# A change to a kernel

A Trainium2 kernel in raw Bass. Each change is traced through the code before it is run; then its result is given, and at the end why.

## The inputs

From the reference program:

~~~python
kernel_name = 'mk_macaron_d2_jaxref_r4_6c9dce'
~~~

The reference program's inputs, by name, type and shape:

~~~text
L0_attn_x: float32 [2, 2048, 256]
L0_attn_W_in: float32 [256, 512]
L0_attn_conv_w: float32 [256, 1, 3]
L0_attn_W_B: float32 [256, 16]
L0_attn_W_C: float32 [256, 16]
L0_attn_W_delta: float32 [256, 256]
L0_attn_delta_base: float32 [256]
L0_attn_W_tau: float32 [256, 256]
L0_attn_A_log: float32 [256, 16]
L0_attn_W_out: float32 [256, 256]
L0_ffn_w_gate: float32 [704, 256]
L0_ffn_w_up: float32 [704, 256]
L0_ffn_w_down: float32 [256, 704]
L1_attn_W_qkv: float32 [256, 3072]
L1_attn_W_o1: float32 [1024, 256]
L1_attn_W_o2: float32 [256, 256]
L1_attn_gamma: float32 [256]
L1_ffn_Wg: float32 [256, 16]
L1_ffn_bg: float32 [16]
L1_ffn_W1: float32 [16, 256, 1024]
L1_ffn_b1: float32 [16, 1024]
L1_ffn_W2: float32 [16, 1024, 256]
L1_ffn_b2: float32 [16, 256]
~~~

## The kernel

This version passes the check below. Parts that the changes do not touch are left out, as marked.

~~~python
from contextlib import ExitStack
import numpy as np
import concourse.bass as bass
from concourse import mybir
F32 = mybir.dt.float32
BF16 = mybir.dt.bfloat16
F16 = mybir.dt.float16
I32 = mybir.dt.int32
U32 = mybir.dt.uint32
ALU = mybir.AluOpType
ACT = mybir.ActivationFunctionType
AX = mybir.AxisListType
P = 128
D = 256
KD = D // P
BATCH, SEQ = 2, 2048
TOK = BATCH * SEQ
NT = TOK // P
GRP = 512
NG = TOK // GRP
# ... lines 21 to 27 left out
        self.eng, self.sem, self.base, self.n = eng, sem, 0, 0
    def start(self, base):
        self.base, self.n = base, 0
# ... lines 31 to 49 left out
    for sem in sems:
# ... lines 51 to 55 left out
def wait_apart(eng, sem, value, met):
    value = eng.to_reg(value)
    eng.wait_ge(*met)
    eng.wait_ge(sem, value)
def rows(t, size=D):
    return bass.ds(t * size, size)
# ... lines 62 to 74 left out
def norm_stats(nc, ctx, name):
    sb = lambda n, s: ctx.enter_context(nc.sbuf_tensor(f"{name}_{n}", s, F32))
    sem = lambda n: nc.alloc_semaphore(name=f"{name}_{n}")
# ... lines 78 to 82 left out
def norm_vector(nc, dve, X, n, tiles=(0, NT)):
# ... lines 84 to 87 left out
    with dve.Fori(first // 4, end // 4) as k:
        for u in range(4):
            t = k * 4 + u
            dve.bn_stats(n["stats"][:, bass.ds(t * 6, 6)], X[:, rows(t)]).then_inc(n["stats_done"], 1)
# ... lines 92 to 131 left out
def ffn_weights(nc, ident, wg_dram, wu_dram, wd_dram, parked):
    sizes = [min(P, FFN - r * P) for r in range(FT)]
    with ExitStack() as ctx:
        sb = lambda n, s: ctx.enter_context(nc.sbuf_tensor(n, s, F32))
        sem = lambda n: nc.alloc_semaphore(name=n)
# ... lines 137 to 143 left out
        turned = [ctx.enter_context(nc.psum_tensor(f"w_turned{i}", [P, 1024], F32)) for i in range(2)]
        loaded, quant, turn, copied, chain, stored, cleared = map(
# ... lines 146 to 170 left out
        def _(dve):
            c = Chain(dve, chain)
# ... lines 173 to 182 left out
        def _(pe):
            for j, (n, kind, r, size, width, at) in enumerate(jobs):
# ... lines 185 to 187 left out
                for c in range(-(-width // P)):
                    cols = min(P, width - c * P)
                    first = (n % 2) * FULL + at + c * P
                    last = pe.transpose(turned[j % 2][0:cols, c * P:c * P + size], wq[0:size, first:first + cols],
# ... lines 192 to 194 left out
        def _(act):
            act.wait_ge(cleared, 1)
            for j, (n, kind, r, size, width, at) in enumerate(jobs):
                act.wait_ge(turn, j + 1)
                for c in range(-(-width // P)):
                    cols = min(P, width - c * P)
                    if kind == "gu":
                        w, rt = divmod(r, FT)
                        dst = wguT[0:cols, c * 2 * FFN + w * FFN + rt * P:c * 2 * FFN + w * FFN + rt * P + size]
                    else:
                        dst = wdT[0:cols, c * D + r * P:c * D + (r + 1) * P]
                    last = act.copy(dst, turned[j % 2][0:cols, c * P:c * P + size])
# ... lines 207 to 216 left out
def ffn(nc, X, ident, parked, name):
    HALF = FFN // 2
    BOTH = FFN + D
    NB, NH = BOTH // QB, FFN // QB
    with ExitStack() as ctx:
        sb = lambda n, s: ctx.enter_context(nc.sbuf_tensor(f"{name}_{n}", s, F32))
        ps = lambda n: ctx.enter_context(nc.psum_tensor(f"{name}_{n}", [P, 512], F32))
        sem = lambda n: nc.alloc_semaphore(name=f"{name}_{n}")
# ... lines 225 to 235 left out
        xn_ready, rounded, xq_ready, hq_ready, x_turned, xT_ready, gate_ready, up_ready, silu_ready, h_taken, \
            h_turned, hT_ready, out_ready, added, chain = map(sem, (
                "xn_ready", "rounded", "xq_ready", "hq_ready", "x_turned", "xT_ready", "gate_ready", "up_ready",
                "silu_ready", "h_taken", "h_turned", "hT_ready", "out_ready", "added", "chain"))
# ... lines 240 to 247 left out
        def _(dve):
            norm_vector(nc, dve, X, norm)
            c = Chain(dve, chain)
            def slot(t, b, has_x, has_h):
                if has_x:
                    dve.tensor_scalar(src[:, FFN:], X[:, rows(t + 2)], norm["mean"][:, bass.ds(t + 2, 1)],
                                      norm["rstd"][:, bass.ds(t + 2, 1)], ALU.subtract, ALU.mult)\
                        .then_inc(xn_ready, 1)
                if has_h:
                    dve.wait_ge(up_ready, t + 1)
                    dve.wait_ge(silu_ready, t + 1)
                    for i in range(2):
                        cols = slice(i * HALF, (i + 1) * HALF)
                        dve.tensor_tensor(src[:, cols], silu[:, cols], up_ps[i][:, 0:HALF], ALU.mult)\
# ... lines 262 to 278 left out
            def add_back(t):
                dve.wait_ge(out_ready, t + 1)
                dve.scalar_tensor_tensor(out=X[:, rows(t)], in0=out_ps[:, 0:D], scalar=0.5,
                                         in1=X[:, rows(t)], op0=ALU.mult, op1=ALU.add).then_inc(added, 1)
# ... lines 283 to 285 left out
            dve.wait_ge(added, NT)
# ... lines 287 to 300 left out
        def _(pe):
            def slot(t, b, has_x, has_h):
# ... lines 303 to 323 left out
                if has_h:
                    wait_unless_first(pe, added, t)
# ... lines 326 to 330 left out
                    last.then_inc(out_ready, 1)
# ... lines 332 to 341 left out
        def _(act):
            norm_scalar(nc, act, norm)
            def slot(t, b, has_x, has_h):
                if has_x:
                    act.wait_ge(x_turned, t + 3)
                    wait_unless_first(act, up_ready, t + 1)
                    act.copy(xqT[:, b * D:(b + 1) * D], xT_ps[:, 0:D]).then_inc(xT_ready, 1)
# ... lines 349 to 352 left out
                if has_h:
                    act.wait_ge(h_turned, t + 1)
                    wait_unless_first(act, out_ready, t)
                    act.copy(hqT[:, 0:3 * P], hT_ps[0][:, 0:3 * P]).then_inc(hT_ready, 1)
                    rest = FFN - 5 * P
                    act.copy(hqT[:, 3 * P:5 * P], hT_ps[1][:, 0:2 * P])
                    act.copy(hqT[0:rest, 5 * P:6 * P], hT_ps[1][0:rest, 2 * P:3 * P]).then_inc(hT_ready, 1)
# ... lines 360 to 378 left out
S_N = 16
CHUNKS = SEQ // GRP
EPS_BAR = 1e-6
def mamba(nc, X, ident, dram, name="mix"):
    with ExitStack() as outer:
        keep = lambda n, s, dt=F32: outer.enter_context(nc.sbuf_tensor(f"{name}_{n}", s, dt))
        val = keep("val", [P, KD * TOK])
        gate = keep("gate", [P, KD * TOK])
        u = keep("u", [P, KD * TOK])
# ... lines 388 to 391 left out
        with ExitStack() as ctx:
            BC = ctx.enter_context(nc.sbuf_tensor(name + "_BC", [2 * S_N, TOK], F32))
            mamba_delta(nc, dram, val, u, BC, A, w_out, name + "_dt")
            mamba_scan(nc, X, ident, val, gate, u, BC, A, w_out, mean, rstd, name + "_scan")
def mamba_project(nc, X, ident, dram, val, gate, mean, rstd, name):
    with ExitStack() as ctx:
        sb = lambda n, s: ctx.enter_context(nc.sbuf_tensor(f"{name}_{n}", s, F32))
        ps = lambda n: ctx.enter_context(nc.psum_tensor(f"{name}_{n}", [P, 512], F32))
        sem = lambda n: nc.alloc_semaphore(name=f"{name}_{n}")
# ... lines 401 to 406 left out
        w_loaded, xn_ready, x_turned, xT_ready, z_ready, z_taken, kept = map(
# ... lines 408 to 414 left out
        def _(dve):
# ... lines 416 to 418 left out
            def normed(g, b):
                if not (isinstance(g, int) and g < 2):
                    dve.wait_ge(x_turned, g - 1)
                for j in range(GT):
                    t = g * GT + j
                    last = dve.tensor_scalar(xn[:, (b * GT + j) * D:(b * GT + j + 1) * D], X[:, rows(t)],
                                             norm["mean"][:, bass.ds(t, 1)], norm["rstd"][:, bass.ds(t, 1)],
# ... lines 426 to 455 left out
        def _(act):
            norm_scalar(nc, act, norm)
            def first(g, b):
# ... lines 459 to 461 left out
                for c in range(KD):
                    last = act.copy(xT[:, (b * KD + c) * GRP:(b * KD + c + 1) * GRP], xT_ps[c][:, :])
                last.then_inc(xT_ready, 1)
            def second(g, b):
                act.wait_ge(z_ready, g + 1)
                for m in range(KD):
                    act.copy(val[:, bass.ds(g * GRP + m * TOK, GRP)], z_ps[m][:, :])
                for m in range(KD):
                    last = act.activation(gate[:, bass.ds(g * GRP + m * TOK, GRP)], z_ps[KD + m][:, :], ACT.Silu)
# ... lines 471 to 473 left out
def mamba_delta(nc, dram, val, u, BC, A, w_out, name):
    with ExitStack() as ctx:
        sb = lambda n, s: ctx.enter_context(nc.sbuf_tensor(f"{name}_{n}", s, F32))
        ps = lambda n: ctx.enter_context(nc.psum_tensor(f"{name}_{n}", [P, 512], F32))
        sem = lambda n: nc.alloc_semaphore(name=f"{name}_{n}")
# ... lines 479 to 490 left out
        w_loaded, conv_chain, conv_done, u_ready, proj_ready, comb_ready, tau_ready, e_ready, one_ready, \
            ln_ready, dt_chain, delta_ready, a_ready, a_exp, dt_mag, series_step, series_ready, du_ready = map(sem, (
# ... lines 493 to 510 left out
        def _(dve):
# ... lines 512 to 514 left out
            for i, (m, b) in enumerate(PIECES):
                o = m * TOK + b * SEQ
# ... lines 517 to 528 left out
            with dve.Fori(0, NG // 2) as k:
                for b in range(2):
# ... lines 531 to 547 left out
                    for m in range(KD):
                        cols = slice(m * GRP, (m + 1) * GRP)
                        dve.scalar_tensor_tensor(out=val[:, bass.ds(g * GRP + m * TOK, GRP)],
                                                 in0=half(tau, b)[:, cols], scalar=0.0, in1=lb[:, cols],
                                                 op0=ALU.max, op1=ALU.add).then_inc(delta_ready, 1)
            dve.wait_ge(delta_ready, (NG + 2) * KD)
        @block.gpsimd
        def _(pool):
            pool.wait_ge(w_loaded, LOADS * 16)
            with pool.Fori(0, NG // 2) as k:
                for b in range(2):
                    g = k * 2 + b
                    wait_apart(pool, e_ready, PRIMED + g + 1, (w_loaded, LOADS * 16))
                    pool.tensor_scalar(half(mag, b), half(e, b), -0.5, 1.0, ALU.mult, ALU.add).then_inc(series_step, 1)
                    pool.wait_ge(series_step, g + 1)
                    pool.tensor_tensor(half(mag, b), half(mag, b), half(e, b), ALU.mult).then_inc(series_ready, 1)
                    for m in range(KD):
                        at = bass.ds(g * GRP + m * TOK, GRP)
                        wait_apart(pool, delta_ready, (g + 2) * KD + m + 1, (w_loaded, LOADS * 16))
                        pool.tensor_tensor(u[:, at], u[:, at], val[:, at], ALU.mult).then_inc(du_ready, 1)
            pool.wait_ge(du_ready, NG * KD)
        @block.tensor
        def _(pe):
            pe.wait_ge(w_loaded, LOADS * 16)
            with pe.Fori(0, NG) as g:
                pe.wait_ge(u_ready, len(PIECES))
                pe.wait_ge(comb_ready, PRIMED + g)
                x = [u[:, bass.ds(g * GRP + c * TOK, GRP)] for c in range(KD)]
                for c in range(KD):
                    pe.matmul(bc_ps[0:2 * S_N, :], w_bc[:, c * 2 * S_N:(c + 1) * 2 * S_N], x[c],
                              start=(c == 0), stop=(c == KD - 1))
                for m in range(KD):
                    for c in range(KD):
                        last = pe.matmul(comb_ps[m][:, :], w_delta[:, c * D + m * P:c * D + (m + 1) * P], x[c],
                                         start=(c == 0), stop=(c == KD - 1))
                last.then_inc(proj_ready, 1)
                pe.wait_ge(comb_ready, PRIMED + g + 1)
                pe.wait_ge(e_ready, PRIMED + g)
                for m in range(KD):
                    for c in range(KD):
                        last = pe.matmul(tau_ps[m][:, :], w_tau[:, c * D + m * P:c * D + (m + 1) * P],
                                         comb[:, c * GRP:(c + 1) * GRP], start=(c == 0), stop=(c == KD - 1))
                last.then_inc(tau_ready, 1)
        @block.scalar
        def _(act):
            prime(act, comb_ready, e_ready)
            act.wait_ge(w_loaded, LOADS * 16)
            act.activation(A[:, :], a_log[:, :], ACT.Exp).then_inc(a_exp, 1)
            for i, (m, b) in enumerate(PIECES):
                act.wait_ge(conv_done, i + 1)
                piece = u[:, m * TOK + b * SEQ:m * TOK + (b + 1) * SEQ]
                act.activation(piece, piece, ACT.Silu).then_inc(u_ready, 1)
            with act.Fori(0, NG // 2) as k:
                for b in range(2):
                    g = k * 2 + b
                    act.wait_ge(proj_ready, g + 1)
                    act.copy(BC[:, bass.ds(g * GRP, GRP)], bc_ps[0:2 * S_N, :])
                    for m in range(KD):
                        last = act.activation(comb[:, m * GRP:(m + 1) * GRP], comb_ps[m][:, :], ACT.Identity,
                                              bias=base[:, m:m + 1])
                    last.then_inc(comb_ready, 1)
                    act.wait_ge(tau_ready, g + 1)
                    act.wait_ge(delta_ready, (g + 1) * KD)
                    for m in range(KD):
                        cols = slice(m * GRP, (m + 1) * GRP)
                        act.copy(half(tau, b)[:, cols], tau_ps[m][:, :])
                        last = act.activation(half(mag, b)[:, cols], tau_ps[m][:, :], ACT.Abs)
                    last.then_inc(dt_mag, 1)
                    act.wait_ge(dt_mag, g + 1)
                    act.activation(half(e, b), half(mag, b), ACT.Exp, scale=-1.0).then_inc(e_ready, 1)
                    act.wait_ge(one_ready, g + 1)
                    act.activation(half(ln, b), half(one_e, b), ACT.Ln).then_inc(ln_ready, 1)
def mamba_scan(nc, X, ident, delta, gate, du, BC, A, w_out, mean, rstd, name):
    W = KD * GRP
    AHEAD = 2
    with ExitStack() as ctx:
        sb = lambda n, s: ctx.enter_context(nc.sbuf_tensor(f"{name}_{n}", s, F32))
        ps = lambda n: ctx.enter_context(nc.psum_tensor(f"{name}_{n}", [P, 512], F32))
        sem = lambda n: nc.alloc_semaphore(name=f"{name}_{n}")
        state, carry = sb("state", [P, KD * S_N]), sb("carry", [P, NG])
# ... lines 628 to 633 stand in the diff
        xn = sb("xn", [P, D])
# ... lines 635 to 644 stand in the diff
        def turns(eng, body):
            with eng.Fori(0, NG - 1) as g:
                body(g, False)
            body(NG - 1, True)
        @block.gpsimd
        def _(pool):
            prime(pool, *[input_ready] * AHEAD)
            c = Chain(pool, pool_chain)
# ... lines 653 to 659 stand in the diff
                    c.n += 1
                    c.link(pool.tensor_tensor(cols(tanh, b, 1), cols(tanh, b, 1), cols(den, b, 0), ALU.mult))
                    pool.wait_ge(inverse_ready, unit + 1)
                    both = lambda ap: ap.rearrange("p (m t) -> p m t", m=KD)
                    one = inv[:, b * GRP:(b + 1) * GRP].unsqueeze(1).to_broadcast([P, KD, GRP])
                    c.link(pool.tensor_tensor(both(cols(tanh, b)), both(cols(tanh, b)), one, ALU.mult))
                    pool.wait_ge(factors, unit + 1)
                    pool.tensor_tensor(cols(dub, b), cols(dub, b), cols(tanh, b), ALU.mult).then_inc(input_ready, 1)
            turns(pool, body)
        @block.scalar
        def _(act):
            act.wait_ge(set_up, 1)
            def body(g, last):
                x = [delta[:, bass.ds(g * GRP + m * TOK, GRP)] for m in range(KD)]
                for n in range(S_N):
                    b, unit = n % 2, g * S_N + n
                    a = lambda m, t: t[:, m * S_N + n:m * S_N + n + 1]
                    wait_apart(act, input_ready, unit + AHEAD - 1, (set_up, 1))
                    for m in range(KD):
                        act.activation(cols(den, b, m), x[m], ACT.Identity, scale=a(m, A), bias=eps[:, 0:1])
                    for m in range(KD):
                        act.activation(cols(tanh, b, m), x[m], ACT.Tanh, scale=a(m, half_A))
                    wait_apart(act, scanned, (unit + AHEAD - 1) * KD, (set_up, 1))
# ... lines 683 to 688 stand in the diff
            prime(dve, *[scanned] * (AHEAD * KD), *[hc_ready] * AHEAD, yg_ready, added)
            dve.memset(eps[:, :], EPS_BAR)
            dve.memset(state[:, :], 0.0)
            c = Chain(dve, chain)
            c.link(dve.memset(carry[:, :], 1.0))
            c.link(dve.memset(carry[:, :].rearrange("p (b c) -> p b c", b=BATCH)[:, :, 0:1], 0.0))
            dve.tensor_scalar(half_A[:, :], A[:, :], 0.5, None, ALU.mult).then_inc(set_up, 1)
            dve.wait_ge(set_up, 1)
            def make_input(g, n):
                b, unit = n % 2, g * S_N + n
                dve.wait_ge(bars_ready, unit + 1)
                one = inv[:, b * GRP:(b + 1) * GRP]
                dve.wait_ge(input_ready, unit + AHEAD - 1)
                dve.tensor_tensor(one, cols(den, b, 0), cols(den, b, 1), ALU.mult).then_inc(pair_ready, 1)
                dve.scalar_tensor_tensor(out=cols(tanh, b), in0=cols(a_bar, b), scalar=1.0,
                                         in1=cols(tanh, b), op0=ALU.add, op1=ALU.mult).then_inc(expm1_ready, 1)
                dve.wait_ge(pair_ready, unit + 1)
# ... lines 706 to 715 stand in the diff
                dve.wait_ge(hc_ready, unit + AHEAD)
                for m in range(KD):
                    at = m * S_N + n
                    dve.tensor_tensor_scan(cols(hs, 0, m), cols(a_bar, b, m), cols(dub, b, m),
                                           state[:, at:at + 1], ALU.mult, ALU.add).then_inc(scanned, 1)
                dve.wait_ge(c_ready, unit + 1)
                if n >= 2:
                    dve.wait_ge(summed, unit - 1)
                dve.wait_ge(scanned, (unit + AHEAD + 1) * KD)
                for m in range(KD):
                    at = m * S_N + n
                    dve.tensor_copy(state[:, at:at + 1], hs[:, (m + 1) * GRP - 1:(m + 1) * GRP])
                    done = dve.tensor_tensor(cols(hc, b, m), cols(hs, 0, m), c_ps[b][:, :], ALU.mult)
                done.then_inc(hc_ready, 1)
            def add_out(g):
                dve.wait_ge(out_ready, g + 1)
                for j in range(GT):
                    t = g * GT + j
                    dve.wait_ge(added, PRIMED + t)
                    dve.tensor_scalar(xn[:, :], X[:, rows(t)], mean[:, bass.ds(t, 1)],
                                      rstd[:, bass.ds(t, 1)], ALU.subtract, ALU.mult).then_inc(xn_chain, 1)
                    dve.wait_ge(xn_chain, t * 2 + 1)
                    dve.tensor_tensor(xn[:, :], xn[:, :], X[:, rows(t)], ALU.add).then_inc(xn_chain, 1)
                    dve.wait_ge(xn_chain, t * 2 + 2)
                    dve.tensor_tensor(X[:, rows(t)], xn[:, :], out_ps[j // 2][:, (j % 2) * D:(j % 2 + 1) * D],
                                      ALU.add).then_inc(added, 1)
            def body(g, last, out_of_before):
                c.start(2 + g)
                dve.wait_ge(hc_ready, g * S_N + AHEAD)
                c.link(dve.tensor_scalar(state[:, :], state[:, :], carry[:, bass.ds(g, 1)], None, ALU.mult))
                for n in range(S_N):
                    if n + 1 < S_N:
                        make_input(g, n + 1)
                    elif not last:
                        make_input(g + 1, 0)
                    recur(g, n)
                    if n == 1 and out_of_before:
                        add_out(g - 1)
                dve.wait_ge(summed, (g + 1) * S_N)
                for m in range(KD):
                    done = dve.tensor_tensor(cols(yg, 0, m), y_ps[m][:, :],
                                             gate[:, bass.ds(g * GRP + m * TOK, GRP)], ALU.mult)
                done.then_inc(yg_ready, 1)
            make_input(0, 0)
            body(0, False, False)
            with dve.Fori(1, NG - 1) as g:
                body(g, False, True)
            body(NG - 1, True, True)
            add_out(NG - 1)
            dve.wait_ge(added, PRIMED + NT)
        @block.tensor
        def _(pe):
            select = lambda n: ident[0:2 * S_N, n:n + 1].to_broadcast([2 * S_N, P])
            def spread_b(g, n):
                pe.matmul(b_ps[n % 2][:, :], select(n), BC[:, bass.ds(g * GRP, GRP)], start=True, stop=True)\
                    .then_inc(b_ready, 1)
            def spread_c(g, n):
                pe.matmul(c_ps[n % 2][:, :], select(S_N + n), BC[:, bass.ds(g * GRP, GRP)], start=True, stop=True)\
                    .then_inc(c_ready, 1)
            def body(g, last):
                pe.wait_ge(yg_ready, PRIMED + g)
                for n in range(S_N):
# ... lines 778 to 783 stand in the diff
                    for m in range(KD):
                        done = pe.matmul(y_ps[m][:, :], ident[:, :], cols(hc, n % 2, m),
                                         start=(n == 0), stop=(n == S_N - 1))
                    done.then_inc(summed, 1)
                    if ahead:
                        wait_apart(pe, hc_ready, unit + AHEAD + 1, (set_up, 1))
                        spread_c(*ahead)
                pe.wait_ge(yg_ready, PRIMED + g + 1)
                pe.wait_ge(added, PRIMED + g * GT)
                for j in range(GT):
                    for c in range(KD):
                        done = pe.matmul(out_ps[j // 2][:, (j % 2) * D:(j % 2 + 1) * D],
                                         yg[:, c * GRP + j * P:c * GRP + (j + 1) * P],
                                         w_out[:, c * D:(c + 1) * D], start=(c == 0), stop=(c == KD - 1))
                done.then_inc(out_ready, 1)
            for n in range(AHEAD):
                spread_b(0, n)
                spread_c(0, n)
            turns(pe, body)
EXPERTS, HID = 16, 1024
CAP = TOK // EXPERTS
CT = CAP // P
HT = HID // P
OUTSIDE = 1 << 20
def moe(nc, X, ident, dram, name):
    slots_in = nc.dram_tensor(f"{name}_slots_in", (TOK, D), F32, kind="Internal").ap()
    slots_out = nc.dram_tensor(f"{name}_slots_out", (TOK, D), F32, kind="Internal").ap()
    with ExitStack() as outer:
        keep = lambda n, s, dt=F32: outer.enter_context(nc.sbuf_tensor(f"{name}_{n}", s, dt))
        ksem = lambda n: nc.alloc_semaphore(name=f"{name}_{n}")
        wide = keep("wide", [P, NT * D])
        weight = keep("weight", [P, NT])
        put, get = keep("put", [P, NT], U32), keep("get", [P, NT], U32)
        w1, w2 = keep("w1", [P, 2 * KD * HID]), keep("w2", [P, 2 * HT * D])
        b1, b2 = keep("b1", [P, 2 * HT]), keep("b2", [P, 2 * D])
        w_loaded = [ksem("w_loaded0"), ksem("w_loaded1")]
        def load_expert(sp, e, b):
            sp.dma_start(w1[:, b * KD * HID:(b + 1) * KD * HID].rearrange("p (c n) -> p c n", c=KD),
                         dram["W1"][bass.ds(e, 1)].rearrange("e (c p) n -> p (e c) n", p=P)).then_inc(w_loaded[b], 16)
            sp.dma_start(w2[:, b * HT * D:(b + 1) * HT * D].rearrange("p (c n) -> p c n", c=HT),
                         dram["W2"][bass.ds(e, 1)].rearrange("e (c p) n -> p (e c) n", p=P)).then_inc(w_loaded[b], 16)
            sp.dma_start(b1[:, b * HT:(b + 1) * HT], dram["b1"][bass.ds(e, 1)].rearrange("e (c p) -> p (e c)", p=P),
                         allow_slow_non_contiguous=True).then_inc(w_loaded[b], 16)
            sp.dma_start(b2[:, b * D:(b + 1) * D], dram["b2"][bass.ds(e, 1)].to_broadcast([P, D]))\
                .then_inc(w_loaded[b], 16)
        moe_route(nc, X, ident, dram, wide, weight, put, get, slots_in, load_expert, name + "_route")
        moe_experts(nc, ident, w1, w2, b1, b2, w_loaded, load_expert, slots_in, slots_out, name + "_exp")
        moe_combine(nc, X, wide, weight, get, slots_out, name + "_comb")
def moe_route(nc, X, ident, dram, wide, weight, put, get, slots_in, load_expert, name):
    NE = NT * EXPERTS
    with ExitStack() as ctx:
        sb = lambda n, s, dt=F32: ctx.enter_context(nc.sbuf_tensor(f"{name}_{n}", s, dt))
        ps = lambda n: ctx.enter_context(nc.psum_tensor(f"{name}_{n}", [P, 512], F32))
        sem = lambda n: nc.alloc_semaphore(name=f"{name}_{n}")
        norm = norm_stats(nc, ctx, name)
        wg, bg = sb("wg", [P, KD * EXPERTS]), sb("bg", [P, EXPERTS])
        zero = sb("zero", [P, D])
        xs, xT = sb("xs", [P, 2 * D]), sb("xT", [P, 2 * D])
        logits, exps = sb("logits", [P, NE]), sb("exps", [P, NE])
        best, total = sb("best", [P, NT]), sb("total", [P, NT])
        is_best, expert_of = sb("is_best", [P, NE]), sb("expert_of", [P, NT])
        number = sb("number", [P, NE])
        onehot, onehot16 = sb("onehot", [P, NE]), sb("onehot16", [P, NE], BF16)
        before, ones = sb("before", [P, P], BF16), sb("ones", [P, P], BF16)
        carry, tile_sum, run = sb("carry", [P, NE]), sb("tile_sum", [P, NE]), sb("run", [P, NE])
        place = sb("place", [P, NT])
        kept, lost = sb("kept", [P, NT]), sb("lost", [P, NT])
        xT_ps = [ps("xT0"), ps("xT1")]
        logit_ps = [ps("logit0"), ps("logit1")]
        place_ps, sum_ps = ps("place_ps"), ps("sum_ps")
        w_loaded, zero_set, zeroed, made, xn_ready, xs_ready, x_turned, xT_ready, logit_ready, logit_taken, \
            chain, shifted, exp_ready, hot_ready, placed, put_ready, sent = map(sem, (
                "w_loaded", "zero_set", "zeroed", "made", "xn_ready", "xs_ready", "x_turned", "xT_ready",
                "logit_ready", "logit_taken", "chain", "shifted", "exp_ready", "hot_ready", "placed",
                "put_ready", "sent"))
        te = lambda ap: ap.rearrange("p (t e) -> p t e", e=EXPERTS)
        block = ctx.enter_context(nc.Block())
        @block.sync
        def _(sp):
            sp.dma_start(wg[:, :].rearrange("p (c e) -> p c e", c=KD),
# ... lines 864 to 873 left out
        def _(pool):
# ... lines 875 to 883 left out
            for t in range(NT):
                pool.indirect_dma_start(slots_in, bass.IndirectOffsetOnAxis(ap=put[:, t:t + 1], axis=0),
                                        wide[:, t * D:(t + 1) * D], None,
                                        bounds_check=TOK - 1, oob_is_err=False).then_inc(sent, 16)
            pool.wait_ge(sent, NT * 16)
        @block.vector
        def _(dve):
            prime(dve, logit_taken)
            norm_vector(nc, dve, X, norm)
            with dve.Fori(0, NT // 4) as k:
                for u in range(4):
                    t = k * 4 + u
                    dve.tensor_scalar(wide[:, rows(t)], X[:, rows(t)], norm["mean"][:, bass.ds(t, 1)],
                                      norm["rstd"][:, bass.ds(t, 1)], ALU.subtract, ALU.mult).then_inc(xn_ready, 1)
            dve.wait_ge(w_loaded, 2 * 16)
            with dve.Fori(0, NT // 2) as k:
                for b in range(2):
                    t = k * 2 + b
                    dve.wait_ge(logit_ready, PRIMED + t + 1)
                    dve.tensor_tensor(logits[:, bass.ds(t * EXPERTS, EXPERTS)], logit_ps[b][:, 0:EXPERTS],
                                      bg[:, :], ALU.add).then_inc(logit_taken, 1)
            dve.wait_ge(logit_taken, PRIMED + NT)
            c = Chain(dve, chain)
# ... lines 907 to 934 left out
            c.link(dve.tensor_scalar(get[:, :], place[:, :], float(TOK - 1), None, ALU.min))
# ... lines 936 to 963 left out
        def _(act):
            norm_scalar(nc, act, norm)
            def first(t, b):
# ... lines 967 to 969 left out
                act.copy(xs[:, b * D:(b + 1) * D], wide[:, rows(t)]).then_inc(xs_ready, 1)
            def second(t, b):
# ... lines 972 to 974 left out
                act.copy(xT[:, b * D:(b + 1) * D], xT_ps[b][:, 0:D]).then_inc(xT_ready, 1)
# ... lines 976 to 978 left out
def moe_experts(nc, ident, w1, w2, b1, b2, w_loaded, load_expert, slots_in, slots_out, name):
    with ExitStack() as ctx:
        sb = lambda n, s: ctx.enter_context(nc.sbuf_tensor(f"{name}_{n}", s, F32))
        ps = lambda n: ctx.enter_context(nc.psum_tensor(f"{name}_{n}", [P, 512], F32))
        sem = lambda n: nc.alloc_semaphore(name=f"{name}_{n}")
# ... lines 984 to 991 left out
        x_turned, xT_ready, h_ready, relu_ready, y_ready, y_taken = map(sem, (
            "x_turned", "xT_ready", "h_ready", "relu_ready", "y_ready", "y_taken"))
        block = ctx.enter_context(nc.Block())
        def load_x(sp, e, b):
            sp.dma_start(x[:, b * CT * D:(b + 1) * CT * D].rearrange("p (s d) -> p s d", d=D),
                         slots_in[bass.ds(e * CAP, CAP), :].rearrange("(s p) d -> p s d", p=P))\
# ... lines 998 to 1010 left out
        def _(pool):
            with pool.Fori(0, EXPERTS // 2) as k:
                for b in range(2):
                    e = k * 2 + b
                    pool.wait_ge(y_taken, PRIMED + e + 1)
                    pool.dma_start(slots_out[bass.ds(e * CAP, CAP), :].rearrange("(s p) d -> p s d", p=P),
# ... lines 1017 to 1065 left out
        def _(act):
            prime(act, xT_ready)
            def take_x(e):
                act.wait_ge(x_turned, e + 1)
                act.wait_ge(h_ready, PRIMED + e * HT)
                act.copy(xT[:, :], xT_ps[:, :]).then_inc(xT_ready, 1)
# ... lines 1072 to 1101 left out
def moe_combine(nc, X, wide, weight, get, slots_out, name):
    PARTS = 4
    with ExitStack() as ctx:
        fetched = [nc.alloc_semaphore(name=f"{name}_fetched{i}") for i in range(PARTS)]
        added = nc.alloc_semaphore(name=f"{name}_added")
        block = ctx.enter_context(nc.Block())
        @block.gpsimd
        def _(pool):
            for t in range(NT):
                pool.indirect_dma_start(wide[:, t * D:(t + 1) * D], None, slots_out,
                                        bass.IndirectOffsetOnAxis(ap=get[:, t:t + 1], axis=0))\
                    .then_inc(fetched[t * PARTS // NT], 16)
        @block.vector
        def _(dve):
            for i in range(PARTS):
                dve.wait_ge(fetched[i], NT // PARTS * 16)
                with dve.Fori(i * NT // PARTS, (i + 1) * NT // PARTS) as t:
                    dve.scalar_tensor_tensor(out=X[:, rows(t)], in0=wide[:, rows(t)], scalar=weight[:, bass.ds(t, 1)],
                                             in1=X[:, rows(t)], op0=ALU.mult, op1=ALU.add).then_inc(added, 1)
            dve.wait_ge(added, NT)
HEADS, HEAD = 16, 64
PAIR = 2 * HEAD
# ... lines 1124 to 1139 left out
def attention(nc, X, ident, dram, rope, name="att"):
    with ExitStack() as outer:
        keep = lambda n, s, dt=F32: outer.enter_context(nc.sbuf_tensor(f"{name}_{n}", s, dt))
        unit, per_unit, soft = keep("unit", [P, 3]), keep("per_unit", [P, 3]), keep("soft", [P, 1])
        attention_units(nc, ident, dram, unit, per_unit, soft, name + "_units")
        for b in range(BATCH):
            with ExitStack() as ctx:
                acc = ctx.enter_context(nc.sbuf_tensor(f"{name}_acc{b}", [P, QT * D], F32))
                with ExitStack() as inner:
# ... lines 1149 to 1151 left out
                    attention_heads(nc, ident, dram, rope, xh, xl, unit, per_unit, soft, acc, f"{name}_b{b}")
                attention_out(nc, X, ident, dram, acc, b, f"{name}_out{b}")
def attention_units(nc, ident, dram, unit, per_unit, soft, name):
    with ExitStack() as ctx:
        sb = lambda n, s: ctx.enter_context(nc.sbuf_tensor(f"{name}_{n}", s, F32))
        ps = lambda n: ctx.enter_context(nc.psum_tensor(f"{name}_{n}", [P, 512], F32))
        sem = lambda n: nc.alloc_semaphore(name=f"{name}_{n}")
# ... lines 1159 to 1163 left out
        peaks_ready, turned, diagonal_ready, spread, chain = map(
            sem, ("peaks_ready", "turned", "diagonal_ready", "spread", "chain"))
# ... lines 1166 to 1172 left out
        def _(dve):
            k = Chain(dve, chain)
# ... lines 1175 to 1189 left out
            k.link(dve.tensor_copy(unit[:, :], spread_ps[:, 0:3]))
            k.link(dve.reciprocal(per_unit[:, :], unit[:, :]))
            k.link(dve.tensor_tensor(soft[:, :], unit[:, 0:1], unit[:, 1:2], ALU.mult))
# ... lines 1193 to 1199 left out
def attention_norm(nc, X, ident, xh, xl, batch, name):
    T0 = batch * QT
    with ExitStack() as ctx:
        sb = lambda n, s: ctx.enter_context(nc.sbuf_tensor(f"{name}_{n}", s, F32))
        ps = lambda n: ctx.enter_context(nc.psum_tensor(f"{name}_{n}", [P, 512], F32))
        sem = lambda n: nc.alloc_semaphore(name=f"{name}_{n}")
# ... lines 1206 to 1208 left out
        xn_ready, x_turned, xh_ready, xl_ready = map(sem, ("xn_ready", "x_turned", "xh_ready", "xl_ready"))
# ... lines 1210 to 1242 left out
        def _(act):
            norm_scalar(nc, act, norm, (T0, T0 + QT))
            for t in range(QT):
                act.wait_ge(x_turned, t + 1)
                for c in range(KD):
                    last = act.copy(xh[:, c * SEQ + t * P:c * SEQ + (t + 1) * P], xT_ps[t % 2][:, c * P:(c + 1) * P])
# ... lines 1249 to 1267 left out
    earlier = [SIDE[u] for u in sorted(SIDE) if u < v and exists(SIDE[u])]
# ... lines 1269 to 1280 left out
def attention_heads(nc, ident, dram, rope, xh, xl, unit, per_unit, soft, acc, name):
    with ExitStack() as ctx:
        sb = lambda n, s, dt=F32: ctx.enter_context(nc.sbuf_tensor(f"{name}_{n}", s, dt))
        ps = lambda n, w=512: ctx.enter_context(nc.psum_tensor(f"{name}_{n}", [P, w], F32))
        sem = lambda n: nc.alloc_semaphore(name=f"{name}_{n}")
# ... lines 1286 to 1312 left out
        masks, w_step, w_split, qk_projected, raw_ready, rope_step, roped, v_projected, v_high, v_ready, scored, \
            found, maxed, expd, p_turned, high_ready, low_ready, p_done, part_taken, chain, lows, shares, shared, \
            joined, \
            join_step, normed, h_turned, hT_ready, o_ready, added = map(sem, (
                "masks", "w_step", "w_split", "qk_projected", "raw_ready", "rope_step", "roped", "v_projected",
                "v_high", "v_ready", "scored", "found", "maxed", "expd", "p_turned", "high_ready", "low_ready",
                "p_done", "part_taken", "chain", "lows", "shares", "shared", "joined", "join_step", "normed", "h_turned",
                "hT_ready", "o_ready", "added"))
# ... lines 1321 to 1352 left out
        def _(sp):
            def turn(t, b, _, kind):
# ... lines 1355 to 1357 left out
                for w in range(3):
                    sp.dma_start(w_pair[:, w * KD * PAIR:(w + 1) * KD * PAIR].rearrange("p (c n) -> p c n", c=KD),
                                 dram["W_qkv"][:, bass.ds((t + 1) * PAIR + w * INNER, PAIR)]
# ... lines 1361 to 1370 left out
                sp.dma_start(wo[:, (1 - b) * D:(2 - b) * D], dram["W_o1"][bass.ds((t + 1) * PAIR, PAIR), :])\
# ... lines 1372 to 1456 left out
        def _(pe):
# ... lines 1458 to 1470 left out
            def side(t, b, loads, job, before, bank):
# ... lines 1472 to 1479 left out
                elif what == "out":
                    pe.wait_ge(added, out_count(t, i + 1))
                elif what == "v of the turn before":
                    wait_unless_first(pe, v_ready, v_count(t, 0))
                elif what == "out of the turn before":
                    pe.wait_ge(added, out_count(t, 0))
                what, i = job
                if what == "qk":
# ... lines 1488 to 1490 left out
                    for c in range(KD):
                        tokens = slice(c * SEQ + i % CH * GRP, c * SEQ + (i % CH + 1) * GRP)
                        cols = slice((w * KD + c) * PAIR, (w * KD + c + 1) * PAIR)
                        pe.matmul(side_ps[:, :], wh[:, cols], xh[:, tokens], start=(c == 0), stop=False)
                        pe.matmul(side_ps[:, :], wh[:, cols], xl[:, tokens], start=False, stop=False)
                        last = pe.matmul(side_ps[:, :], wl[:, cols], xh[:, tokens], start=False, stop=(c == KD - 1))
                    last.then_inc(qk_projected, 1)
                elif what == "v":
                    for j in range(GT):
                        out = side_ps[:, j * P:(j + 1) * P]
                        for c in range(KD):
                            tokens = slice(c * SEQ + (i * GT + j) * P, c * SEQ + (i * GT + j + 1) * P)
                            cols = slice((2 * KD + c) * PAIR, (2 * KD + c + 1) * PAIR)
                            pe.matmul(out, xh[:, tokens], wh[:, cols], start=(c == 0), stop=False)
                            pe.matmul(out, xh[:, tokens], wl[:, cols], start=False, stop=False)
                            last = pe.matmul(out, xl[:, tokens], wh[:, cols], start=False, stop=(c == KD - 1))
# ... lines 1507 to 1571 left out
        def _(act):
# ... lines 1573 to 1585 left out
            def side(t, b, side_ps, what, i):
                if what == "qk":
# ... lines 1588 to 1590 left out
                    act.copy(raw[:, r * GRP:(r + 1) * GRP], side_ps[:, :]).then_inc(raw_ready, 1)
                elif what == "v":
# ... lines 1593 to 1596 left out
                    act.copy(vh[:, at:at + GRP], side_ps[:, :]).then_inc(v_high, 1)
                elif what == "turn":
                    act.wait_ge(h_turned, turn_count(t, i + 1))
                    act.wait_ge(o_ready, out_count(t, 2 * (i - 1) if i >= 2 else 0))
                    act.copy(headsT[:, i % 2 * GRP:(i % 2 + 1) * GRP], side_ps[:, :]).then_inc(hT_ready, 1)
            def high_part(t, m):
                wait_unless_first(act, p_done, piece(t, m - 1))
                for c in range(banks_of(m)):
# ... lines 1605 to 1607 left out
                    act.copy(prob_high[:, at:at + width], turn_ps[c][:, 0:width]).then_inc(high_ready, 3 - banks_of(m))
# ... lines 1609 to 1617 left out
        def _(dve):
            dve.memset(acc[:, :], 0.0).then_inc(added, PRIMED)
            dve.wait_ge(tables, 32)
            c, cr = Chain(dve, chain), Chain(dve, rope_step)
# ... lines 1622 to 1645 left out
            def side(t, b, side_ps, what, i):
# ... lines 1647 to 1651 left out
                elif what == "out":
                    dve.wait_ge(o_ready, out_count(t, i + 1))
                    dve.wait_ge(added, out_count(t, 0))
                    at = slice(i * 2 * D, (i + 1) * 2 * D)
                    dve.tensor_tensor(acc[:, at], acc[:, at], side_ps[:, :], ALU.add).then_inc(added, 1)
# ... lines 1657 to 1688 left out
            def join_sums(t, h, group):
# ... lines 1690 to 1695 left out
                else:
                    dve.wait_ge(chain, n * STEPS + A_STEPS + (3, 4, 5, 6)[group - 1])
# ... lines 1698 to 1705 left out
                elif group == 3:
                    steps = (dve.tensor_scalar(inv[:, :], inv[:, :], unit[:, 2:3], None, ALU.mult),)
# ... lines 1708 to 1711 left out
                for step in steps:
                    step.then_inc(chain, 1)
            in_turns(dve, turn)
            dve.wait_ge(added, out_count(PAIRS, OUT_JOBS))
def attention_out(nc, X, ident, dram, acc, batch, name):
    T0 = batch * QT
    with ExitStack() as ctx:
        sb = lambda n, s: ctx.enter_context(nc.sbuf_tensor(f"{name}_{n}", s, F32))
        ps = lambda n: ctx.enter_context(nc.psum_tensor(f"{name}_{n}", [P, 512], F32))
        sem = lambda n: nc.alloc_semaphore(name=f"{name}_{n}")
# ... lines 1722 to 1727 left out
        w_loaded, r_ready, r_turned, rT_ready, y_ready, y_taken, stats_ready, mv_ready, std_ready, chain, added, shift_ready, \
            y_normed, y_scaled = map(sem, ("w_loaded", "r_ready", "r_turned", "rT_ready", "y_ready", "y_taken", "stats_ready", "mv_ready",
                  "std_ready", "chain", "added", "shift_ready", "y_normed", "y_scaled"))
# ... lines 1731 to 1738 left out
        def _(act):
# ... lines 1740 to 1743 left out
            def second(t, b):
# ... lines 1745 to 1747 left out
                act.copy(rT[:, b * D:(b + 1) * D], rT_ps[b][:, 0:D]).then_inc(rT_ready, 1)
# ... lines 1749 to 1777 left out
        def _(dve):
            prime(dve, y_taken)
            dve.memset(eps[:, :], LN_EPS)
            with dve.Fori(0, QT // 2) as k:
                for b in range(2):
                    t = k * 2 + b
                    dve.wait_ge(y_ready, PRIMED + t + 1)
                    dve.bn_stats(stats[:, bass.ds(t * 6, 6)], y_ps[b][:, 0:D]).then_inc(stats_ready, 1)
# ... lines 1786 to 1789 left out
            c = Chain(dve, chain)
# ... lines 1791 to 1806 left out
            for g in range(steps + 1):
# ... lines 1808 to 1812 left out
                if g >= 1:
                    dve.wait_ge(y_scaled, g)
                    at = slice((T0 + (g - 1) * GT) * D, (T0 + g * GT) * D)
                    dve.tensor_tensor(X[:, at], X[:, at], y[:, (g - 1) * GT * D:g * GT * D], ALU.add)\
                        .then_inc(added, 1)
            dve.wait_ge(added, steps)
def macaron(nc, dram, rope, out):
    with ExitStack() as ctx:
        keep = lambda n, s: ctx.enter_context(nc.sbuf_tensor(n, s, F32))
# ... lines 1822 to 1853 left out
~~~

## The check

Each version is built for the chip and then run in the instruction-level simulator with its race detector on. The run must end, and the outputs must be finite and agree with the reference within bounds. A version can fail by a data race, a semaphore race, a deadlock, NaN or inf, wrong values, a read of memory that it has not written, or a refusal by the build. The simulator fills memory that was never written with NaN and refuses most reads of bytes that still belong to an earlier tile.

## Change 1, to the kernel above

~~~diff
--- before.py
+++ after.py
@@ -628,6 +628,7 @@
         eps = sb("eps_bar", [P, 1])
         half_A = sb("half_A", [P, KD * S_N])
         a_bar, tanh, den = (sb(n, [P, AHEAD * W]) for n in ("a_bar", "tanh", "den"))
+        b_row = sb("b_row", [P, AHEAD * GRP])
         dub, inv = sb("dub", [P, AHEAD * W]), sb("inv", [P, AHEAD * GRP])
         hs, hc = sb("h", [P, W]), sb("hc", [P, AHEAD * W])
         yg = sb("yg", [P, W])
@@ -635,10 +636,10 @@
         b_ps, c_ps = [ps("b0"), ps("b1")], [ps("c0"), ps("c1")]
         y_ps, out_ps = [ps("y0"), ps("y1")], [ps("o0"), ps("o1")]
         set_up, b_ready, c_ready, bars_ready, pair_ready, factors, input_ready, scanned, hc_ready, summed, \
-            yg_ready, out_ready, added, chain, xn_chain, pool_chain, expm1_ready, inverse_ready = map(sem, (
+            yg_ready, out_ready, added, chain, xn_chain, pool_chain, expm1_ready, inverse_ready, b_copied = map(sem, (
                 "set_up", "b_ready", "c_ready", "bars_ready", "pair_ready", "factors", "input_ready", "scanned",
                 "hc_ready", "summed", "yg_ready", "out_ready", "added", "chain", "xn_chain", "pool_chain",
-                "expm1_ready", "inverse_ready"))
+                "expm1_ready", "inverse_ready", "b_copied"))
         block = ctx.enter_context(nc.Block())
         cols = lambda buf, b, m=None: (buf[:, b * W:(b + 1) * W] if m is None
                                        else buf[:, b * W + m * GRP:b * W + (m + 1) * GRP])
@@ -653,7 +654,12 @@
             def body(g, last):
                 for n in range(S_N):
                     b, unit = n % 2, g * S_N + n
-                    c.start(unit * 3)
+                    c.start(unit * 4)
+                    pool.wait_ge(b_copied, unit + 1)
+                    wait_apart(pool, scanned, (unit + AHEAD - 1) * KD, (set_up, 1))
+                    pool.tensor_tensor(cols(dub, b, 1), du[:, bass.ds(g * GRP + TOK, GRP)],
+                                       b_row[:, b * GRP:(b + 1) * GRP], ALU.mult).then_inc(pool_chain, 1)
+                    c.n += 1
                     pool.wait_ge(expm1_ready, unit + 1)
                     pool.tensor_tensor(cols(tanh, b, 0), cols(tanh, b, 0), cols(den, b, 1), ALU.mult)\
                         .then_inc(pool_chain, 1)
@@ -683,6 +689,8 @@
                     for m in range(KD):
                         done = act.activation(cols(a_bar, b, m), x[m], ACT.Exp, scale=a(m, A))
                     done.then_inc(bars_ready, 1)
+                    act.wait_ge(b_ready, unit + 1)
+                    act.copy(b_row[:, b * GRP:(b + 1) * GRP], b_ps[b][:, :]).then_inc(b_copied, 1)
             turns(act, body)
         @block.vector
         def _(dve):
@@ -706,10 +714,8 @@
                 dve.reciprocal(one, one).then_inc(inverse_ready, 1)
                 dve.wait_ge(b_ready, unit + 1)
                 dve.wait_ge(scanned, (unit + AHEAD - 1) * KD)
-                for m in range(KD):
-                    done = dve.tensor_tensor(cols(dub, b, m), du[:, bass.ds(g * GRP + m * TOK, GRP)],
-                                             b_ps[b][:, :], ALU.mult)
-                done.then_inc(factors, 1)
+                dve.tensor_tensor(cols(dub, b, 0), du[:, bass.ds(g * GRP, GRP)], b_ps[b][:, :], ALU.mult)\
+                    .then_inc(factors, 1)
             def recur(g, n):
                 b, unit = n % 2, g * S_N + n
                 dve.wait_ge(input_ready, unit + AHEAD + 1)
@@ -778,6 +784,7 @@
                     unit = g * S_N + n
                     ahead = (g, n + AHEAD) if n + AHEAD < S_N else None if last else (g + 1, n + AHEAD - S_N)
                     if ahead:
+                        pe.wait_ge(b_copied, unit + 1)
                         wait_apart(pe, factors, unit + 1, (set_up, 1))
                         spread_b(*ahead)
                     pe.wait_ge(hc_ready, unit + AHEAD + 1)
~~~

### Trace

1. The hunks, in order.
- Hunk 1: new SBUF tensor `b_row`, [128, 2·512] fp32, two slots of 512 columns.
- Hunk 2: new semaphore `b_copied`.
- Hunk 3 (GpSimd): the chain base goes from `unit * 3` to `unit * 4`; new waits on `b_copied` and `scanned`; a new `tensor_tensor` writes `cols(dub, b, 1)` from `du` and `b_row` and increments `pool_chain`.
- Hunk 4 (ScalarE): after the Exp pair, a wait on `b_ready` and a copy of `b_ps[b]` into slot b of `b_row`, incrementing `b_copied`.
- Hunk 5 (VectorE): `make_input` now writes only `cols(dub, b, 0)` from `b_ps[b]`; `factors` moves onto that instruction.
- Hunk 6 (TensorE): `pe.wait_ge(b_copied, unit + 1)` before `spread_b(*ahead)`.

2. Legality and shapes. The GpSimd instruction has three SBUF operands, each [128, 512] fp32: `cols(dub, b, 1)` is columns b·1024+512 to b·1024+1024, `du` is read at `g * GRP + TOK`, which is the old `m = 1` offset, and `b_row` at b·512. No PSUM operand reaches GpSimd. ScalarE reads PSUM [128, 512] and writes SBUF, an allowed pair. For g = 7, `du` is read at 3584+4096 = 7680 to 8192, exactly the width `KD * TOK` = 8192. `b_row` adds 4 KiB per partition; the full total cannot be formed from the printed lines.

3. First read of `b_row`. ScalarE writes slot b for unit u and increments `b_copied` to u+1; GpSimd reads after `pool.wait_ge(b_copied, unit + 1)`. Unit 0 reads slot 0 after count 1, unit 1 slot 1 after count 2, unit 127 slot 1 after count 128. Every read follows its write.

4. Is `b_row` overwritten while GpSimd still reads it? `input_ready` is primed to 2, and GpSimd unit u raises it to u+3. ScalarE unit u starts with `wait_apart(act, input_ready, unit + AHEAD - 1, ...)`, that is u+1, reached when GpSimd unit u−2 has finished its last instruction. Unit 2 waits for 3, the end of GpSimd unit 0, the previous reader of slot 0. That last instruction sits behind two `c.link` waits on `pool_chain`, which count the new instruction. The wait closes the reuse.

5. The chain count. Per unit `pool_chain` is raised by the new instruction, the `tanh` 0 multiply, and two `c.link` calls: four, matching `c.start(unit * 4)`. Unit 0: n goes 1, 2, then links at 3 and 4. Unit 1 starts at base 4; unit 127 at 508 and ends at 512. The body of `link` is left out. With a link waiting for base+n, the final `pool.tensor_tensor(cols(dub, b), cols(dub, b), cols(tanh, b), ...)` follows count 4u+4, which includes the write of `cols(dub, b, 1)`; half 0 is covered by `pool.wait_ge(factors, unit + 1)`.

6. Is `cols(dub, b, 1)` overwritten under the scan? `scanned` is primed to 4 and `recur` of unit u adds 2, ending at 2(u+3). GpSimd unit u waits for (u+1)·2, the end of the scans of unit u−2, which read the same slot. Unit 0 waits 2 and unit 1 waits 4, both met by the prime; unit 2 waits 6, the end of unit 0's scans. This is the value the removed VectorE loop waited for, and VectorE keeps that wait for half 0. No wait left with the removed loop.

7. Deadlock. ScalarE's copy for unit u needs `b_ready` at u+1. Units 0 and 1 are spread in the prologue. `spread_b` for unit u+2 is issued in TensorE's step u after `b_copied` u+1 and `factors` u+1. ScalarE copy 2 needs `b_ready` 3, from TensorE step 0, which needs copy 0 and `make_input(0, 0)`, both earlier. TensorE step u−2 also follows its step u−3 wait on `hc_ready`, met by `recur` of unit u−3, which needs GpSimd unit u−3 and so only copy u−3. At the end, units 126 and 127 have no `ahead`, and `b_ready` reaches 128 at step 125. Every wait points to a smaller unit, so no cycle forms.

8. TensorE's overwrite of `b_ps[b]`. The matmul for unit u+2 writes the bank that unit u used. It now waits for both readers: `b_copied` u+1 for ScalarE, `factors` u+1 for VectorE. The write is ordered after both reads, and both readers of unit u+2 wait for `b_ready` u+3.

9. The two readers of `b_ps[b]` against each other. Each `ps` tensor is [128, 512] fp32, 2 KiB per partition, one whole bank over all four quadrants. For unit 0:
- ScalarE: Exp pair with `done.then_inc(bars_ready, 1)`, then `act.wait_ge(b_ready, unit + 1)`, then `act.copy(b_row[...], b_ps[b][:, :])`.
- VectorE: `dve.wait_ge(bars_ready, unit + 1)`, the `one` multiply, the `scalar_tensor_tensor`, the `pair_ready` wait, the reciprocal, `dve.wait_ge(b_ready, unit + 1)`, the `scanned` wait, then `dve.tensor_tensor(cols(dub, b, 0), ..., b_ps[b][:, :], ALU.mult)`.

10. Does VectorE's read follow ScalarE's copy? VectorE never waits on `b_copied`. `bars_ready` at 1 fires on the Exp before the copy, so it does not cover the copy. `input_ready` at 1 and `scanned` at 2 are met by the primes; for a middle unit such as 40 they stand for GpSimd unit 38 and the scans of unit 38, which cover copy 38 and not copy 40. Among VectorE's earlier instructions, `recur` of unit 38 waits for `input_ready` 41, again GpSimd unit 38. No path runs from copy u to VectorE's read u.

11. Does ScalarE's copy follow VectorE's read? ScalarE waits on `input_ready`, `scanned`, `set_up` and `b_ready`, never on `factors`. For unit 0 the first two are primed, and `b_ready` 1 comes from the prologue matmul. For unit u, `b_ready` u+1 implies only `factors` u−1. No path runs in this direction either.

12. What the pair amounts to. Both accesses are reads, so no write lies between them. The Trainium skill, "PSUM — Partial Sum Buffer", states that any two different engines on the same bank and quadrant at once raise a collision error, a ScalarE read with a VectorE read included, and that colliding readers mostly get wrong data. Before the change VectorE was the only reader of `b_ps`; hunk 4 adds a second engine on the same bank with no ordering. The unordered pair exists for each of the 128 units, first at unit 0 on `b0`. In time the copy likely starts right after the Exp while VectorE works through three instructions, but no semaphore makes that an order.

13. Values. Apart from that pair, `du` half 1 times the copied B row is the same fp32 product as before, so the arithmetic is unchanged.

14. Weighing. SBUF reuse of `b_row` and `dub`, the chain count, and TensorE's overwrite are each closed by a quoted wait, and no cycle of waits was found. The remaining fault is the ScalarE read and VectorE read of `b_ps[b]`, unordered on every schedule from unit 0. The forecast is a PSUM bank conflict reported as a data race; the doubt is whether the detector treats a read against a read in one bank as a conflict.

Verdict before the run: it fails with a data race (chance of passing: 17 in 100).

### Result

The version failed with a data race.

~~~text
PsumBankConflict: PSUM bank conflict (core 0): DVE READ(mix_scan_b0) and the earlier Activation READ(mix_scan_b0) both use PSUM bank 0, partitions 0-31, and nothing orders them: the earlier instruction is Activation instruction #362 and engine DVE is only synchronized with Activation instructions through #361.
Prior Instruction I-2653 : ACT TensorCopy wait:S[mix_scan_b_ready]>=R[Activation_tmp_2626] out=[dt.float32@mix_scan_b_row_set:[[1024, 128], [1, 512]]] in=[dt.float32@mix_scan_b0_set:[[512, 128], [1, 512]]]  update:S[mix_scan_b_copied]++1
Current Instruction I-3178 : DVE TensorTensor wait:S[mix_scan_scanned]>=2 out=[dt.float32@mix_scan_dub_set:[[2048, 128], [1, 512]]] in=[dt.float32@mix_u_set:[[8192, 128], [1, 512]], dt.float32@mix_scan_b0_set:[[512, 128], [1, 512]]] op=AluOpType.mult  update:S[mix_scan_factors]++1
~~~

## Trying a fix

Steps 9 to 12 found this fault: Prior I-2653 is the unit 0 copy from `b_ps[0]`, Current I-3178 the VectorE product, and synchronization through Activation #361 stops before copy #362. VectorE must wait for `b_copied` before reading the bank.

~~~diff
--- before.py
+++ after.py
@@ -714,4 +714,5 @@
                 dve.reciprocal(one, one).then_inc(inverse_ready, 1)
                 dve.wait_ge(b_ready, unit + 1)
+                dve.wait_ge(b_copied, unit + 1)
                 dve.wait_ge(scanned, (unit + AHEAD - 1) * KD)
                 dve.tensor_tensor(cols(dub, b, 0), du[:, bass.ds(g * GRP, GRP)], b_ps[b][:, :], ALU.mult)\
~~~

The wait puts VectorE's read of unit u after ScalarE's copy u on both banks. No cycle follows: copy u needs `b_ready` u+1, which VectorE already awaits, and `input_ready` and `scanned` counts belonging to unit u−2, while `make_input` of u precedes only `recur` of u−1. TensorE's overwrite stays behind both readers. No count or space changes; the small risk is a second fault hidden in the new GpSimd lines. Chance of passing: 88 in 100.

The patched version passed the check.

The run confirms that `dve.wait_ge(b_copied, unit + 1)` closes the reported pair without a deadlock in the simulator; the patched version was not run on a chip. It cures the fault and keeps the split. It gives up the overlap of the two reads and any schedule in which VectorE reads the bank first. The forecast's "precedes only `recur` of u−1" is false: `make_input` of u precedes every later `recur` too. A ScalarE wait on `factors` before its copy is another place, not run.

## Why change 1 failed

The deciding rule comes from the Trainium skill, "PSUM — Partial Sum Buffer": two engines may not access one bank and quadrant at once, read against read included. Before the change one engine, VectorE, read the bank, so the matmul's semaphore and `factors` were enough.

A chip is exposed too (not run): by that page, reads that overlap in time raise `PSUM_COLLISION` with status 1004 and mostly return wrong data.

The trace in hindsight. The forecast was right, and steps 10 to 12 decided it and hold. The last sentence of step 7 is too broad: waits such as `act.wait_ge(b_ready, unit + 1)` and `pool.wait_ge(b_copied, unit + 1)` point to the same unit, not a smaller one, though no cycle follows from them. The result settles the doubt of step 14: the detector reports a read against a read in one bank, on `b0` at unit 0 as step 12 stated. Step 5 rested on the left-out body of `Chain.link`, and step 4 on it and on the left-out `prime`; steps 6, 7, 10 and 11 rested on `prime`. The patched version leaves both bodies unchanged and passed, so no second fault showed. The timing remark in step 12 was a guess, not run.

To carry over. When a change lets a second engine read or write a PSUM bank and quadrant that another engine already uses, check that semaphores order the two accesses against each other, a read against a read included; two readers that both wait on the matmul's semaphore are not ordered by that.
